# A change to a kernel

A Trainium2 kernel in raw Bass. Each change is traced through the code before it is run; then its result is given, and at the end why.

## The inputs

The reference program's inputs, by name, type and shape:

~~~text
dense_ctx: float32 [512, 16]
ids: int32 [512, 39]
tbl_0: float32 [12500, 32]
tbl_1: float32 [125000, 32]
tbl_2: float32 [1000, 32]
tbl_3: float32 [12500, 32]
tbl_4: float32 [12500, 32]
tbl_5: float32 [125000, 32]
tbl_6: float32 [1000, 32]
tbl_7: float32 [1250, 32]
tbl_8: float32 [125000, 32]
tbl_9: float32 [1000, 32]
tbl_10: float32 [1250, 32]
tbl_11: float32 [125000, 32]
tbl_12: float32 [12500, 32]
tbl_13: float32 [125000, 32]
tbl_14: float32 [12500, 32]
tbl_15: float32 [1000, 32]
tbl_16: float32 [1250, 32]
tbl_17: float32 [125000, 32]
tbl_18: float32 [1000, 32]
tbl_19: float32 [12500, 32]
tbl_20: float32 [1250, 32]
tbl_21: float32 [12500, 32]
tbl_22: float32 [1250, 32]
tbl_23: float32 [1000, 32]
tbl_24: float32 [1000, 32]
tbl_25: float32 [1000, 32]
tbl_26: float32 [12500, 32]
tbl_27: float32 [1000, 32]
tbl_28: float32 [12500, 32]
tbl_29: float32 [12500, 32]
tbl_30: float32 [1000, 32]
tbl_31: float32 [1000, 32]
tbl_32: float32 [12500, 32]
tbl_33: float32 [1250, 32]
tbl_34: float32 [1250, 32]
tbl_35: float32 [12500, 32]
tbl_36: float32 [12500, 32]
tbl_37: float32 [1000, 32]
tbl_38: float32 [12500, 32]
W_top1: float32 [757, 512]
b_top1: float32 [512]
W_top2: float32 [512, 256]
b_top2: float32 [256]
W_top3: float32 [256, 1]
L0_rec_w: float32 [32, 741, 32]
~~~

## The kernel

This version passes the check below.

~~~python
from contextlib import ExitStack
import numpy as np
import concourse.bass as bass
from concourse import mybir
ALU = mybir.AluOpType
ACT = mybir.ActivationFunctionType
F32 = mybir.dt.float32
F32R = mybir.dt.float32r
I32 = mybir.dt.int32
P = 128
F = 39
K = 32
B = 512
NCHUNK = B // P
G = P // K
NBLK = -(-F // G)
NDENSE = 16
H1, H2 = 512, 256
M1, M2 = H1 // P, H2 // P
ORDER = list(range(F))
GROUP = 3
XSLOTS = 4
WCHUNK = 14
WSLOTS = 3
ZTILES = P // G
ZM = ZTILES // G
def in_block(J):
    return min(G, F - G * J)
def make_schedule():
    groups = []
    for J in range(NBLK):
        n = in_block(J)
        src = [G * J + r for r in range(n)]
        every = list(range(G))
        whole = J - J % GROUP
        for s in src:
            for I0 in range(0, whole, GROUP):
                groups.append((J, I0, GROUP, [[(s, every)]] * GROUP))
        for I in range(whole, J):
            groups.append((J, I, 1, [[(s, every)] for s in src[:GROUP]]))
        if n > GROUP and J > whole:
            groups.append((J, whole, J - whole, [[(src[GROUP], every)]] * (J - whole)))
        s = src
        if n == 4:
            groups.append((J, J, 1, [[(s[2], [0]), (s[0], [1]), (s[1], [2, 3])], [(s[3], [0, 2])]]))
        else:
            groups.append((J, J, 1, [[(s[2], [0]), (s[0], [1]), (s[1], [2])]]))
    return groups
GROUPS = make_schedule()
NGROUP = len(GROUPS)
TILE_BASE = [0]
PASS_BASE = [0]
for _g in GROUPS:
    TILE_BASE.append(TILE_BASE[-1] + len(_g[3]))
    PASS_BASE.append(PASS_BASE[-1] + sum(len(t) for t in _g[3]))
NTILE, NPASS = TILE_BASE[-1], PASS_BASE[-1]
NZ = -(-NTILE // ZTILES)
NWCHUNK = -(-NPASS // WCHUNK)
WCOLS = WCHUNK * P
NWCOL = -(-NWCHUNK // G)
GROUP_OF_TILE = [g for g in range(NGROUP) for _ in GROUPS[g][3]]
LAST_GROUP = [max(g for g in range(NGROUP) if GROUPS[g][0] == J) for J in range(NBLK)]
FIRST_GROUP = [min(g for g in range(NGROUP) if GROUPS[g][0] == J) for J in range(NBLK)]
EARLY_Z = 4
SEL_LAG = 2
def plan():
    steps, done, summed_z = [], 0, 0
    early = None
    def sums(upto, exact):
        nonlocal done, early
        end = TILE_BASE[upto + 1] if upto >= 0 else 0
        while done < end and (exact or end - done >= G - done % G):
            n = min(G - done % G, end - done)
            steps.append(("sums", done, n))
            done += n
            if done % ZTILES == 0 or done == NTILE:
                steps.append(("z", (done - 1) // ZTILES, sum(s[0] == "sums" for s in steps)))
                if (done - 1) // ZTILES == EARLY_Z - 1:
                    early = 0
    wait = 0
    for J in range(NBLK):
        steps.append(("turn", J))
        for g in range(FIRST_GROUP[J], LAST_GROUP[J] + 1):
            steps.append(("tiles", g))
            sums(g - SEL_LAG, False)
            sums(g - XSLOTS + 1, True)
            if early is not None and early < M1:
                wait += 1
                if wait % 3 == 0:
                    steps.append(("early", early))
                    early += 1
    sums(NGROUP - 1, True)
    while early < M1:
        steps.append(("early", early))
        early += 1
    return steps
PLAN = plan()
def pair_of(a, b):
    i, j = min(a, b), max(a, b)
    return i * (2 * F - i - 1) // 2 + (j - i - 1)
def lay_out_weights(w, W_top1):
    wst = np.zeros((NWCOL, G, K, WCHUNK, G, K), w.dtype)
    w1 = np.zeros((NZ * P, H1), W_top1.dtype)
    n = 0
    for g, (J, I0, nI, tiles) in enumerate(GROUPS):
        for i, tile in enumerate(tiles):
            I = I0 + i if nI > 1 else I0
            t = TILE_BASE[g] + i
            for src, rows in tile:
                c, at = n // WCHUNK, n % WCHUNK
                for r in rows:
                    a, b = ORDER[src], ORDER[G * I + r]
                    block = w[:, pair_of(a, b), :]
                    wst[c // G, c % G, :, at, r, :] = block if a > b else block.T
                    z = (t // ZTILES) * P + (t % G) * K + (t % ZTILES // G) * G + r
                    w1[z] = W_top1[pair_of(a, b)]
                n += 1
    return wst.reshape(NWCOL, P, WCOLS), w1
def dlrm_tower(nc, tables, ids, dense_t, wst, w1, w1d, w2, columns, y):
    with ExitStack() as ctx:
        def sb(name, shape, dt=F32):
            return ctx.enter_context(nc.sbuf_tensor(name, shape, dt))
        def sem(name):
            return ctx.enter_context(nc.semaphore(name))
        ids_sb = sb("ids_sb", [P, NCHUNK * F], I32)
        ident = sb("ident", [P, P])
        sel = sb("sel", [P, ZM, K])
        gathered = sb("gathered", [P, 3, NCHUNK, P])
        eT = sb("eT", [P, NBLK, B])
        e_hi = sb("e_hi", [P, 2, B])
        e_lo = sb("e_lo", [P, 2, B])
        stack = sb("stack", [P, 2, G, B])
        w_lo = sb("w_lo", [P, NWCOL, WCOLS])
        w_hi = sb("w_hi", [P, NWCOL, WCOLS])
        wring = sb("wring", [P, WSLOTS, WCHUNK, P])
        prod = sb("prod", [P, XSLOTS, GROUP, B])
        z_sb = sb("z_sb", [P, NZ, B])
        dense_sb = sb("dense_sb", [NDENSE, B])
        w1_sb = sb("w1_sb", [P, NZ, H1])
        w1d_sb = sb("w1d_sb", [NDENSE, H1])
        w2_sb = sb("w2_sb", [P, M1, H2])
        columns_sb = sb("columns_sb", [P, M1 + 2 * M2])
        b1_sb = columns_sb[:, 0:M1]
        b2_sb = columns_sb[:, M1:M1 + M2]
        w3_sb = columns_sb[:, M1 + M2:]
        h_early = sb("h_early", [P, M1, B])
        y_sb = sb("y_sb", [1, B])
        h1_sum = [prod[:, 0, m, :] if m < GROUP else prod[:, 1, 0, :] for m in range(M1)]
        h1_sb = [prod[:, 2, m, :] if m < GROUP else prod[:, 1, 1, :] for m in range(M1)]
        h2_sb = [prod[:, 3, m, :] for m in range(M2)]
        t_ps = [ctx.enter_context(nc.psum_tensor(f"t_ps{i}", [P, GROUP, B], F32)) for i in range(2)]
        z_ps = ctx.enter_context(nc.psum_tensor("z_ps", [P, B], F32))
        side_ps = ctx.enter_context(nc.psum_tensor("side_ps", [P, B], F32))
        h1_ps = [t_ps[0][:, 0, :], t_ps[0][:, 1, :], t_ps[0][:, 2, :], t_ps[1][:, 0, :]]
        h2_ps = [t_ps[1][:, 1, :], t_ps[1][:, 2, :]]
        y_ps = side_ps[0:1, :]
        ids_in = sem("ids_in")
        w_in = [sem(f"w_in{c}") for c in range(NWCOL)]
        mlp_in = sem("mlp_in")
        consts_zero = sem("consts_zero")
        consts_made = sem("consts_made")
        pad_zeroed = sem("pad_zeroed")
        rows_in = [sem(f"rows_in{J}") for J in range(NBLK)]
        turned = sem("turned")
        eT_made = sem("eT_made")
        e_hi_made = sem("e_hi_made")
        e_lo_made = sem("e_lo_made")
        stack_in = [sem(f"stack_in{J}") for J in range(NBLK)]
        w_hi_made = sem("w_hi_made")
        w_lo_made = sem("w_lo_made")
        wring_in = [sem(f"wring_in{i}") for i in range(WSLOTS)]
        tiles_made = sem("tiles_made")
        multiplied = sem("multiplied")
        summed = sem("summed")
        z_kept = sem("z_kept")
        early_made = sem("early_made")
        early_kept = sem("early_kept")
        h1_made = sem("h1_made")
        h1_added = sem("h1_added")
        h1_kept = sem("h1_kept")
        h2_made = sem("h2_made")
        h2_kept = sem("h2_kept")
        y_made = sem("y_made")
        y_kept = sem("y_kept")
        y_out = sem("y_out")
        mlp_loads = [(w1_sb[:, :, :], w1.rearrange("(k p) n -> p k n", p=P)),
                     (w1d_sb[:, :], w1d), (dense_sb[:, :], dense_t),
                     (w2_sb[:, :, :], w2.rearrange("(k p) n -> p k n", p=P)),
                     (columns_sb[:, :], columns)]
        sums = [s for s in PLAN if s[0] == "sums"]
        sums_through = [next(i + 1 for i, s in enumerate(sums) if s[1] + s[2] >= TILE_BASE[g + 1])
                        for g in range(NGROUP)]
        chunk_last_group = [next(g for g in range(NGROUP)
                                 if PASS_BASE[g + 1] >= min(NPASS, (c + 1) * WCHUNK))
                            for c in range(NWCHUNK)]
        block = ctx.enter_context(nc.Block())
        @block.sync
        def _(sp):
            sp.dma_start(ids_sb[:, :], ids).then_inc(ids_in, 16)
            for c in range(NWCOL):
                sp.dma_start(w_lo[:, c, :], wst[c, :, :]).then_inc(w_in[c], 16)
            for dst, src in mlp_loads:
                sp.dma_start(dst, src).then_inc(mlp_in, 16)
            def fill_ring(c):
                sp.wait_ge(w_hi_made, c // G + 1)
                sp.wait_ge(w_lo_made, c // G + 1)
                if c >= WSLOTS:
                    sp.wait_ge(tiles_made, chunk_last_group[c - WSLOTS] + 1)
                q = K * (c % G)
                for i, part in enumerate((w_hi, w_lo, w_hi, w_lo)):
                    sp.dma_start(wring[K * i:K * i + K, c % WSLOTS, :, :].rearrange("p a b -> p (a b)"),
                                 part[q:q + K, c // G, :]).then_inc(wring_in[c % WSLOTS], 16)
            c = 0
            for J in range(NBLK):
                while c < NWCHUNK and (c < WSLOTS or chunk_last_group[c - WSLOTS] < FIRST_GROUP[J]):
                    fill_ring(c)
                    c += 1
                sp.wait_ge(e_lo_made, J + 1)
                if J >= 2:
                    sp.wait_ge(tiles_made, LAST_GROUP[J - 2] + 1)
                for r in range(in_block(J)):
                    for i in (2, 3):
                        sp.dma_start(stack[K * i:K * i + K, J % 2, r, :],
                                     e_lo[K * r:K * r + K, J % 2, :]).then_inc(stack_in[J], 16)
            while c < NWCHUNK:
                fill_ring(c)
                c += 1
            sp.wait_ge(y_kept, 1)
            sp.dma_start(y.rearrange("b o -> o b"), y_sb[:, :]).then_inc(y_out, 16)
            sp.wait_ge(y_out, 16)
        @block.gpsimd
        def _(pool):
            pool.memset(ident[:, :], 0.0).then_inc(consts_zero, 1)
            pool.memset(sel[:, :, :], 1.0).then_inc(consts_zero, 1)
            pool.wait_ge(consts_zero, 2)
            pool.affine_select(out=ident[:, :], in_=ident[:, :], compare_op=ALU.not_equal, fill=1.0, base=0,
                               pattern=[[-1, P]], channel_multiplier=1).then_inc(consts_made, 1)
            pool.affine_select(out=sel[:, :, :], in_=sel[:, :, :], compare_op=ALU.is_ge, fill=0.0, base=0,
                               pattern=[[P, ZM], [-K, K]], channel_multiplier=1).then_inc(consts_made, 1)
            pool.wait_ge(consts_made, 2)
            pool.affine_select(out=sel[:, :, :], in_=sel[:, :, :], compare_op=ALU.is_ge, fill=0.0, base=K - 1,
                               pattern=[[-P, ZM], [K, K]], channel_multiplier=-1).then_inc(consts_made, 1)
            pool.wait_ge(ids_in, 16)
            for J in range(NBLK):
                if J >= 3:
                    pool.wait_ge(turned, J - 2)
                for r in range(in_block(J)):
                    f = ORDER[G * J + r]
                    for b in range(NCHUNK):
                        pool.indirect_dma_start(
                            gathered[:, J % 3, b, K * r:K * r + K], None, tables[f],
                            bass.IndirectOffsetOnAxis(ap=ids_sb[:, F * b + f:F * b + f + 1], axis=0),
                        ).then_inc(rows_in[J], 16)
        @block.scalar
        def _(act):
            for c in range(NWCOL):
                act.wait_ge(w_in[c], 16)
                act.activation(w_hi[:, c, :].bitcast(F32R), w_lo[:, c, :], ACT.Copy).then_inc(w_hi_made, 1)
            for step in PLAN:
                if step[0] == "turn":
                    J = step[1]
                    n = K * in_block(J)
                    act.wait_ge(turned, J + 1)
                    act.activation(eT[0:n, J, :], side_ps[0:n, :], ACT.Copy).then_inc(eT_made, 1)
                    if J >= 2:
                        act.wait_ge(stack_in[J - 2], 16 * G * G)
                    act.activation(e_hi[0:n, J % 2, :].bitcast(F32R), side_ps[0:n, :],
                                   ACT.Copy).then_inc(e_hi_made, 1)
                    act.wait_ge(e_hi_made, J + 1)
                    if J >= 2:
                        act.wait_ge(tiles_made, LAST_GROUP[J - 2] + 1)
                    for r in range(in_block(J)):
                        for i in (0, 1):
                            act.dma_start(stack[K * i:K * i + K, J % 2, r, :],
                                          e_hi[K * r:K * r + K, J % 2, :]).then_inc(stack_in[J], 16)
                elif step[0] == "z":
                    act.wait_ge(summed, step[2])
                    act.activation(z_sb[:, step[1], :], z_ps[:, :], ACT.Copy).then_inc(z_kept, 1)
                elif step[0] == "early":
                    m = step[1]
                    if m == 0:
                        act.wait_ge(mlp_in, 16 * len(mlp_loads))
                    act.wait_ge(early_made, m + 1)
                    act.activation(h_early[:, m, :], side_ps[:, :], ACT.Identity,
                                   bias=b1_sb[:, m:m + 1]).then_inc(early_kept, 1)
            for m in range(M1):
                act.wait_ge(h1_added, m + 1)
                act.activation(h1_sb[m], h1_sum[m], ACT.Relu).then_inc(h1_kept, 1)
            for m in range(M2):
                act.wait_ge(h2_made, m + 1)
                act.activation(h2_sb[m], h2_ps[m], ACT.Relu, bias=b2_sb[:, m:m + 1]).then_inc(h2_kept, 1)
            act.wait_ge(y_made, 1)
            act.activation(y_sb[:, :], y_ps, ACT.Copy).then_inc(y_kept, 1)
        @block.vector
        def _(dve):
            last = in_block(NBLK - 1) * K
            dve.memset(eT[last:P, NBLK - 1, :], 0.0).then_inc(pad_zeroed, 1)
            for c in range(NWCOL):
                dve.wait_ge(w_hi_made, c + 1)
                dve.tensor_tensor(w_lo[:, c, :].bitcast(F32R), w_lo[:, c, :], w_hi[:, c, :],
                                  ALU.subtract).then_inc(w_lo_made, 1)
            dve.wait_ge(pad_zeroed, 1)
            for step in PLAN:
                if step[0] == "turn":
                    J = step[1]
                    n = K * in_block(J)
                    dve.wait_ge(eT_made, J + 1)
                    dve.wait_ge(e_hi_made, J + 1)
                    if J >= 2:
                        dve.wait_ge(stack_in[J - 2], 16 * G * G)
                    dve.tensor_tensor(e_lo[0:n, J % 2, :].bitcast(F32R), eT[0:n, J, :], e_hi[0:n, J % 2, :],
                                      ALU.subtract).then_inc(e_lo_made, 1)
                elif step[0] == "tiles":
                    g = step[1]
                    J, I0, nI, tiles = GROUPS[g]
                    n = len(tiles)
                    dve.wait_ge(tiles_made, g + 1)
                    if g >= XSLOTS:
                        dve.wait_ge(summed, sums_through[g - XSLOTS])
                    if nI > 1:
                        field = eT[:, I0:I0 + n, :]
                    else:
                        field = eT[:, I0:I0 + 1, :].broadcast_to([P, n, B])
                    dve.tensor_tensor(prod[:, g % XSLOTS, 0:n, :], t_ps[g % 2][:, 0:n, :], field,
                                      ALU.mult).then_inc(multiplied, 1)
            for m in range(M1):
                dve.wait_ge(h1_made, m + 1)
                dve.wait_ge(early_kept, m + 1)
                if m == 0:
                    dve.wait_ge(summed, len(sums))
                dve.tensor_tensor(h1_sum[m], h1_ps[m], h_early[:, m, :], ALU.add).then_inc(h1_added, 1)
        @block.tensor
        def _(pe):
            passes = 0
            side_used = []
            def side_free():
                if side_used:
                    pe.wait_ge(*side_used[-1])
            for step in PLAN:
                if step[0] == "turn":
                    J = step[1]
                    n = K * in_block(J)
                    if J == 0:
                        pe.wait_ge(consts_made, 3)
                    pe.wait_ge(rows_in[J], 16 * in_block(J) * NCHUNK)
                    side_free()
                    for b in range(NCHUNK):
                        mm = pe.transpose(side_ps[0:n, P * b:P * b + P], gathered[:, J % 3, b, 0:n], ident[:, :])
                    mm.then_inc(turned, 1)
                    side_used.append((e_hi_made, J + 1))
                elif step[0] == "tiles":
                    g = step[1]
                    J, I0, nI, tiles = GROUPS[g]
                    if g == FIRST_GROUP[J]:
                        pe.wait_ge(stack_in[J], 16 * in_block(J) * G)
                    if g >= 2:
                        pe.wait_ge(multiplied, g - 1)
                    for i, tile in enumerate(tiles):
                        for k, (src, _) in enumerate(tile):
                            c = passes // WCHUNK
                            if passes % WCHUNK == 0:
                                pe.wait_ge(wring_in[c % WSLOTS], 16 * G * (c // WSLOTS + 1))
                            mm = pe.matmul(t_ps[g % 2][:, i, :],
                                           wring[:, c % WSLOTS, passes % WCHUNK, :].bitcast(F32R),
                                           stack[:, J % 2, src - G * J, :].bitcast(F32R),
                                           start=(k == 0), stop=(k == len(tile) - 1))
                            passes += 1
                    mm.then_inc(tiles_made, 1)
                elif step[0] == "sums":
                    for t in range(step[1], step[1] + step[2]):
                        g = GROUP_OF_TILE[t]
                        u = t % ZTILES
                        if t == step[1] or g != GROUP_OF_TILE[t - 1]:
                            pe.wait_ge(multiplied, g + 1)
                        if u == 0 and t > 0:
                            pe.wait_ge(z_kept, t // ZTILES)
                        mm = pe.matmul(z_ps[K * (u % G):K * (u % G) + K, :], sel[:, u // G, :],
                                       prod[:, g % XSLOTS, t - TILE_BASE[g], :],
                                       start=(u < G), stop=(u >= ZTILES - G or t >= NTILE - G))
                    mm.then_inc(summed, 1)
                elif step[0] == "early":
                    m = step[1]
                    if m == 0:
                        pe.wait_ge(mlp_in, 16 * len(mlp_loads))
                        pe.wait_ge(z_kept, EARLY_Z)
                    side_free()
                    cols = slice(P * m, P * m + P)
                    pe.matmul(side_ps[:, :], w1d_sb[:, cols], dense_sb[:, :], start=True, stop=False)
                    for zb in range(EARLY_Z):
                        mm = pe.matmul(side_ps[:, :], w1_sb[:, zb, cols], z_sb[:, zb, :],
                                       start=False, stop=(zb == EARLY_Z - 1))
                    mm.then_inc(early_made, 1)
                    side_used.append((early_kept, m + 1))
            pe.wait_ge(multiplied, NGROUP)
            for m in range(M1):
                for zb in range(EARLY_Z, NZ):
                    pe.wait_ge(z_kept, zb + 1)
                    mm = pe.matmul(h1_ps[m], w1_sb[:, zb, P * m:P * m + P], z_sb[:, zb, :],
                                   start=(zb == EARLY_Z), stop=(zb == NZ - 1))
                mm.then_inc(h1_made, 1)
            for k in range(M1):
                pe.wait_ge(h1_kept, k + 1)
                for m in range(M2):
                    mm = pe.matmul(h2_ps[m], w2_sb[:, k, P * m:P * m + P], h1_sb[k],
                                   start=(k == 0), stop=(k == M1 - 1))
                    if k == M1 - 1:
                        mm.then_inc(h2_made, 1)
            side_free()
            for k in range(M2):
                pe.wait_ge(h2_kept, k + 1)
                mm = pe.matmul(y_ps, w3_sb[:, k:k + 1], h2_sb[k], start=(k == 0), stop=(k == M2 - 1))
            mm.then_inc(y_made, 1)
def kernel(**inputs):
    import concourse.bacc as bacc
    from concourse.bass_utils import run_bass_kernel_spmd
    a = {k: np.asarray(v) for k, v in inputs.items()}
    wst, w1 = lay_out_weights(a["L0_rec_w"], a["W_top1"])
    arrays = {f"tbl_{f}": np.ascontiguousarray(a[f"tbl_{f}"]) for f in range(F)}
    arrays["ids"] = np.ascontiguousarray(a["ids"].reshape(NCHUNK, P, F).transpose(1, 0, 2).reshape(P, -1))
    arrays["dense_t"] = np.ascontiguousarray(a["dense_ctx"].T)
    arrays["wst"], arrays["w1"] = wst, w1
    arrays["w1d"] = np.ascontiguousarray(a["W_top1"][F * (F - 1) // 2:])
    arrays["w2"] = np.ascontiguousarray(a["W_top2"])
    arrays["columns"] = np.concatenate(
        [a[n].reshape(-1, P).T for n in ("b_top1", "b_top2", "W_top3")], axis=1)
    nc = bacc.Bacc("TRN2", target_bir_lowering=False, num_devices=1)
    ap = {name: nc.dram_tensor(name, v.shape, mybir.dt.from_np(v.dtype), kind="ExternalInput").ap()
          for name, v in arrays.items()}
    y = nc.dram_tensor("y", (B, 1), F32, kind="ExternalOutput").ap()
    dlrm_tower(nc, [ap[f"tbl_{f}"] for f in range(F)],
               *(ap[n] for n in ("ids", "dense_t", "wst", "w1", "w1d", "w2", "columns")), y)
    r = run_bass_kernel_spmd(nc, [arrays], core_ids=[0])
    return r.results[0]["y"]
~~~

## The check

Each version is built for the chip and then run in the instruction-level simulator with its race detector on. The run must end, and the outputs must be finite and agree with the reference within bounds. A version can fail by a data race, a semaphore race, a deadlock, NaN or inf, wrong values, a read of memory that it has not written, or a refusal by the build. The simulator fills memory that was never written with NaN and refuses most reads of bytes that still belong to an earlier tile.

## Change 1, to the kernel above

~~~diff
--- before.py
+++ after.py
@@ -4,6 +4,8 @@
 from concourse import mybir
 ALU = mybir.AluOpType
 ACT = mybir.ActivationFunctionType
+BF16 = mybir.dt.bfloat16
+F16 = mybir.dt.float16
 F32 = mybir.dt.float32
 F32R = mybir.dt.float32r
 I32 = mybir.dt.int32
@@ -17,11 +19,20 @@
 NDENSE = 16
 H1, H2 = 512, 256
 M1, M2 = H1 // P, H2 // P
-ORDER = list(range(F))
+TABLE_ROWS = [12500, 125000, 1000, 12500, 12500, 125000, 1000, 1250, 125000, 1000, 1250, 125000, 12500,
+              125000, 12500, 1000, 1250, 125000, 1000, 12500, 1250, 12500, 1250, 1000, 1000, 1000, 12500,
+              1000, 12500, 12500, 1000, 1000, 12500, 1250, 1250, 12500, 12500, 1000, 12500]
+NHOT = 3
+HOT_ROWS = 1000
+NSLICE = 8
+HP = HOT_ROWS // NSLICE
+HOT_BUFS = 3
+HOT_FIELDS = [f for f in range(F) if TABLE_ROWS[f] == HOT_ROWS][:G * NHOT]
+ORDER = HOT_FIELDS + [f for f in range(F) if f not in HOT_FIELDS]
 GROUP = 3
 XSLOTS = 4
 WCHUNK = 14
-WSLOTS = 3
+WSLOTS = 2
 ZTILES = P // G
 ZM = ZTILES // G
 def in_block(J):
@@ -64,8 +75,7 @@
 EARLY_Z = 4
 SEL_LAG = 2
 def plan():
-    steps, done, summed_z = [], 0, 0
-    early = None
+    steps, done, early = [], 0, None
     def sums(upto, exact):
         nonlocal done, early
         end = TILE_BASE[upto + 1] if upto >= 0 else 0
@@ -74,21 +84,36 @@
             steps.append(("sums", done, n))
             done += n
             if done % ZTILES == 0 or done == NTILE:
-                steps.append(("z", (done - 1) // ZTILES, sum(s[0] == "sums" for s in steps)))
-                if (done - 1) // ZTILES == EARLY_Z - 1:
+                zb = (done - 1) // ZTILES
+                steps.append(("z", zb, sum(s[0] == "sums" for s in steps)))
+                if zb == EARLY_Z - 1:
                     early = 0
-    wait = 0
+    def turn(J):
+        return [("keep", J), ("halve", J)] + [("lift", J, r) for r in range(in_block(J))]
+    steps += [("ids", 0), ("split", 0), ("look", 0), ("ids", 1), ("split", 1), ("w", 0), ("look", 1)]
+    steps += turn(0)
+    steps += [("ids", 2), ("split", 2), ("w", 1), ("look", 2)]
+    steps += turn(1)
+    steps += [("w", 2), ("w", 3)]
+    coming = turn(2)
     for J in range(NBLK):
-        steps.append(("turn", J))
+        if J + 1 < NBLK and J >= 2:
+            coming += turn(J + 1)
         for g in range(FIRST_GROUP[J], LAST_GROUP[J] + 1):
+            left = LAST_GROUP[J] - g + 1
+            while coming and (left <= len(coming) or coming[0][1] <= J):
+                steps.append(coming.pop(0))
+                if left > len(coming) and not (coming and coming[0][1] <= J):
+                    break
+            if early is not None and early < M1 and not coming[:0] and g % 2 == 0 and J >= 8:
+                steps.append(("early", early))
+                early += 1
             steps.append(("tiles", g))
             sums(g - SEL_LAG, False)
             sums(g - XSLOTS + 1, True)
-            if early is not None and early < M1:
-                wait += 1
-                if wait % 3 == 0:
-                    steps.append(("early", early))
-                    early += 1
+        if J >= 1:
+            steps += coming
+            coming = []
     sums(NGROUP - 1, True)
     while early < M1:
         steps.append(("early", early))
@@ -116,7 +141,7 @@
                     w1[z] = W_top1[pair_of(a, b)]
                 n += 1
     return wst.reshape(NWCOL, P, WCOLS), w1
-def dlrm_tower(nc, tables, ids, dense_t, wst, w1, w1d, w2, columns, y):
+def dlrm_tower(nc, tables, ids, hot_ids, dense_t, wst, w1, w1d, w2, columns, y):
     with ExitStack() as ctx:
         def sb(name, shape, dt=F32):
             return ctx.enter_context(nc.sbuf_tensor(name, shape, dt))
@@ -125,26 +150,40 @@
         ids_sb = sb("ids_sb", [P, NCHUNK * F], I32)
         ident = sb("ident", [P, P])
         sel = sb("sel", [P, ZM, K])
-        gathered = sb("gathered", [P, 3, NCHUNK, P])
+        gathered = sb("gathered", [P, 2, NCHUNK, P])
         eT = sb("eT", [P, NBLK, B])
-        e_hi = sb("e_hi", [P, 2, B])
-        e_lo = sb("e_lo", [P, 2, B])
+        halves = sb("halves", [P, NCHUNK * G, 4, K])
         stack = sb("stack", [P, 2, G, B])
         w_lo = sb("w_lo", [P, NWCOL, WCOLS])
         w_hi = sb("w_hi", [P, NWCOL, WCOLS])
         wring = sb("wring", [P, WSLOTS, WCHUNK, P])
         prod = sb("prod", [P, XSLOTS, GROUP, B])
-        z_sb = sb("z_sb", [P, NZ, B])
-        dense_sb = sb("dense_sb", [NDENSE, B])
-        w1_sb = sb("w1_sb", [P, NZ, H1])
-        w1d_sb = sb("w1d_sb", [NDENSE, H1])
-        w2_sb = sb("w2_sb", [P, M1, H2])
+        hot = sb("hot", [P, HOT_BUFS, G, B], BF16)
+        slice_rows = sb("slice_rows", [P, NSLICE])
+        slice_rows_int = sb("slice_rows_int", [P, NSLICE], I32)
         columns_sb = sb("columns_sb", [P, M1 + 2 * M2])
         b1_sb = columns_sb[:, 0:M1]
         b2_sb = columns_sb[:, M1:M1 + M2]
         w3_sb = columns_sb[:, M1 + M2:]
-        h_early = sb("h_early", [P, M1, B])
         y_sb = sb("y_sb", [1, B])
+        room = sb("room", [P, (NZ + M1) * B])
+        z_sb = room[:, 0:NZ * B].rearrange("p (k b) -> p k b", k=NZ)
+        h_early = room[:, NZ * B:].rearrange("p (k b) -> p k b", k=M1)
+        ntab = NSLICE * K
+        part_cols = G * NHOT * ntab // 2
+        parts = [room[:, part_cols * i:part_cols * i + part_cols].bitcast(BF16)
+                 .rearrange("p (f c) -> p f c", f=G * NHOT) for i in range(3)]
+        mlp = sb("mlp", [P, NZ * H1 + M1 * H2 + H1 + B])
+        w1_sb = mlp[:, 0:NZ * H1].rearrange("p (k n) -> p k n", k=NZ)
+        at = NZ * H1
+        w2_sb = mlp[:, at:at + M1 * H2].rearrange("p (k n) -> p k n", k=M1)
+        at += M1 * H2
+        w1d_sb = mlp[0:NDENSE, at:at + H1]
+        dense_sb = mlp[0:NDENSE, at + H1:at + H1 + B]
+        tab = mlp[:, 0:G * NHOT * ntab].rearrange("p (f c) -> p f c", f=G * NHOT)
+        ids_half = [mlp[:, NZ * H1 + G * B // 2 * i:NZ * H1 + G * B // 2 * (i + 1)].bitcast(F16)
+                    .rearrange("p (f b) -> p f b", f=G) for i in range(2)]
+        ids_wide = [eT[:, NBLK - G * (i + 1):NBLK - G * i, :].bitcast(I32) for i in range(2)]
         h1_sum = [prod[:, 0, m, :] if m < GROUP else prod[:, 1, 0, :] for m in range(M1)]
         h1_sb = [prod[:, 2, m, :] if m < GROUP else prod[:, 1, 1, :] for m in range(M1)]
         h2_sb = [prod[:, 3, m, :] for m in range(M2)]
@@ -154,18 +193,31 @@
         h1_ps = [t_ps[0][:, 0, :], t_ps[0][:, 1, :], t_ps[0][:, 2, :], t_ps[1][:, 0, :]]
         h2_ps = [t_ps[1][:, 1, :], t_ps[1][:, 2, :]]
         y_ps = side_ps[0:1, :]
+        look_ps = [t_ps[1][:, J, :] for J in range(NHOT)]
         ids_in = sem("ids_in")
+        ids_wide_in = [sem(f"ids_wide_in{J}") for J in range(NHOT)]
+        tab_in = [sem(f"tab_in{J}") for J in range(NHOT)]
         w_in = [sem(f"w_in{c}") for c in range(NWCOL)]
         mlp_in = sem("mlp_in")
         consts_zero = sem("consts_zero")
         consts_made = sem("consts_made")
         pad_zeroed = sem("pad_zeroed")
+        rows_numbered = sem("rows_numbered")
+        rows_made = sem("rows_made")
+        ids_half_made = sem("ids_half_made")
+        part_made = sem("part_made")
+        rest_made = sem("rest_made")
+        hot_made = sem("hot_made")
+        hot_used = sem("hot_used")
         rows_in = [sem(f"rows_in{J}") for J in range(NBLK)]
         turned = sem("turned")
+        turned_back = sem("turned_back")
         eT_made = sem("eT_made")
-        e_hi_made = sem("e_hi_made")
-        e_lo_made = sem("e_lo_made")
-        stack_in = [sem(f"stack_in{J}") for J in range(NBLK)]
+        hi_made = sem("hi_made")
+        lo_made = sem("lo_made")
+        lo_copied = sem("lo_copied")
+        lifted = sem("lifted")
+        stack_made = sem("stack_made")
         w_hi_made = sem("w_hi_made")
         w_lo_made = sem("w_lo_made")
         wring_in = [sem(f"wring_in{i}") for i in range(WSLOTS)]
@@ -183,10 +235,9 @@
         y_made = sem("y_made")
         y_kept = sem("y_kept")
         y_out = sem("y_out")
-        mlp_loads = [(w1_sb[:, :, :], w1.rearrange("(k p) n -> p k n", p=P)),
-                     (w1d_sb[:, :], w1d), (dense_sb[:, :], dense_t),
-                     (w2_sb[:, :, :], w2.rearrange("(k p) n -> p k n", p=P)),
-                     (columns_sb[:, :], columns)]
+        mlp_loads = [(w1_sb, w1.rearrange("(k p) n -> p k n", p=P)),
+                     (w2_sb, w2.rearrange("(k p) n -> p k n", p=P)),
+                     (w1d_sb, w1d), (dense_sb, dense_t), (columns_sb[:, :], columns)]
         sums = [s for s in PLAN if s[0] == "sums"]
         sums_through = [next(i + 1 for i, s in enumerate(sums) if s[1] + s[2] >= TILE_BASE[g + 1])
                         for g in range(NGROUP)]
@@ -196,11 +247,14 @@
         block = ctx.enter_context(nc.Block())
         @block.sync
         def _(sp):
-            sp.dma_start(ids_sb[:, :], ids).then_inc(ids_in, 16)
-            for c in range(NWCOL):
+            def load_hot(J):
+                sp.dma_start(ids_wide[J % 2], hot_ids[J:J + 1, :, :].broadcast_to([P, G, B]))\
+                    .then_inc(ids_wide_in[J], 16)
+                for f in range(G * J, G * J + G):
+                    sp.dma_start(tab[0:HP, f, :], tables[ORDER[f]].rearrange("(p c) d -> p (c d)", c=NSLICE))\
+                        .then_inc(tab_in[J], 16)
+            def load_w(c):
                 sp.dma_start(w_lo[:, c, :], wst[c, :, :]).then_inc(w_in[c], 16)
-            for dst, src in mlp_loads:
-                sp.dma_start(dst, src).then_inc(mlp_in, 16)
             def fill_ring(c):
                 sp.wait_ge(w_hi_made, c // G + 1)
                 sp.wait_ge(w_lo_made, c // G + 1)
@@ -210,21 +264,24 @@
                 for i, part in enumerate((w_hi, w_lo, w_hi, w_lo)):
                     sp.dma_start(wring[K * i:K * i + K, c % WSLOTS, :, :].rearrange("p a b -> p (a b)"),
                                  part[q:q + K, c // G, :]).then_inc(wring_in[c % WSLOTS], 16)
-            c = 0
-            for J in range(NBLK):
-                while c < NWCHUNK and (c < WSLOTS or chunk_last_group[c - WSLOTS] < FIRST_GROUP[J]):
-                    fill_ring(c)
-                    c += 1
-                sp.wait_ge(e_lo_made, J + 1)
-                if J >= 2:
-                    sp.wait_ge(tiles_made, LAST_GROUP[J - 2] + 1)
-                for r in range(in_block(J)):
-                    for i in (2, 3):
-                        sp.dma_start(stack[K * i:K * i + K, J % 2, r, :],
-                                     e_lo[K * r:K * r + K, J % 2, :]).then_inc(stack_in[J], 16)
-            while c < NWCHUNK:
+            sp.dma_start(ids_sb[:, :], ids).then_inc(ids_in, 16)
+            load_hot(0)
+            load_w(0)
+            load_hot(1)
+            sp.wait_ge(ids_half_made, 1)
+            load_hot(2)
+            load_w(1)
+            load_w(2)
+            load_w(3)
+            fill_ring(0)
+            fill_ring(1)
+            sp.wait_ge(rest_made, 2 * NHOT)
+            sp.wait_ge(part_made, 2 * NHOT)
+            sp.wait_ge(hot_made, NHOT * NSLICE)
+            for dst, src in mlp_loads:
+                sp.dma_start(dst, src).then_inc(mlp_in, 16)
+            for c in range(WSLOTS, NWCHUNK):
                 fill_ring(c)
-                c += 1
             sp.wait_ge(y_kept, 1)
             sp.dma_start(y.rearrange("b o -> o b"), y_sb[:, :]).then_inc(y_out, 16)
             sp.wait_ge(y_out, 16)
@@ -232,6 +289,8 @@
         def _(pool):
             pool.memset(ident[:, :], 0.0).then_inc(consts_zero, 1)
             pool.memset(sel[:, :, :], 1.0).then_inc(consts_zero, 1)
+            pool.iota(slice_rows_int[:, :], pattern=[[1, NSLICE]], base=0,
+                      channel_multiplier=NSLICE).then_inc(rows_numbered, 1)
             pool.wait_ge(consts_zero, 2)
             pool.affine_select(out=ident[:, :], in_=ident[:, :], compare_op=ALU.not_equal, fill=1.0, base=0,
                                pattern=[[-1, P]], channel_multiplier=1).then_inc(consts_made, 1)
@@ -241,38 +300,89 @@
             pool.affine_select(out=sel[:, :, :], in_=sel[:, :, :], compare_op=ALU.is_ge, fill=0.0, base=K - 1,
                                pattern=[[-P, ZM], [K, K]], channel_multiplier=-1).then_inc(consts_made, 1)
             pool.wait_ge(ids_in, 16)
-            for J in range(NBLK):
-                if J >= 3:
-                    pool.wait_ge(turned, J - 2)
+            for J in range(NHOT, NBLK):
+                if J >= NHOT + 2:
+                    pool.wait_ge(turned, J - 2 - NHOT + 1)
+                    pool.wait_ge(lo_made, J - 2 + 1)
                 for r in range(in_block(J)):
                     f = ORDER[G * J + r]
                     for b in range(NCHUNK):
                         pool.indirect_dma_start(
-                            gathered[:, J % 3, b, K * r:K * r + K], None, tables[f],
+                            gathered[:, J % 2, b, K * r:K * r + K], None, tables[f],
                             bass.IndirectOffsetOnAxis(ap=ids_sb[:, F * b + f:F * b + f + 1], axis=0),
                         ).then_inc(rows_in[J], 16)
         @block.scalar
         def _(act):
-            for c in range(NWCOL):
-                act.wait_ge(w_in[c], 16)
-                act.activation(w_hi[:, c, :].bitcast(F32R), w_lo[:, c, :], ACT.Copy).then_inc(w_hi_made, 1)
+            act.wait_ge(rows_numbered, 1)
+            act.activation(slice_rows[:, :], slice_rows_int[:, :], ACT.Copy).then_inc(rows_made, 1)
+            looked_up = 0
             for step in PLAN:
-                if step[0] == "turn":
+                if step[0] == "w":
+                    c = step[1]
+                    act.wait_ge(w_in[c], 16)
+                    act.activation(w_hi[:, c, :].bitcast(F32R), w_lo[:, c, :], ACT.Copy).then_inc(w_hi_made, 1)
+                elif step[0] == "ids":
+                    J = step[1]
+                    act.wait_ge(ids_wide_in[J], 16)
+                    if J >= 2:
+                        act.wait_ge(hot_made, NSLICE * (J - 1))
+                    act.activation(ids_half[J % 2], ids_wide[J % 2], ACT.Copy).then_inc(ids_half_made, 1)
+                elif step[0] == "split":
+                    J = step[1]
+                    of = slice(G * J, G * J + G)
+                    act.wait_ge(tab_in[J], 16 * G)
+                    act.activation(parts[0][0:HP, of, :], tab[0:HP, of, :], ACT.Copy).then_inc(part_made, 1)
+                    act.wait_ge(rest_made, 2 * J + 1)
+                    act.activation(parts[1][0:HP, of, :], tab[0:HP, of, :], ACT.Copy).then_inc(part_made, 1)
+                elif step[0] == "keep":
                     J = step[1]
                     n = K * in_block(J)
-                    act.wait_ge(turned, J + 1)
-                    act.activation(eT[0:n, J, :], side_ps[0:n, :], ACT.Copy).then_inc(eT_made, 1)
-                    if J >= 2:
-                        act.wait_ge(stack_in[J - 2], 16 * G * G)
-                    act.activation(e_hi[0:n, J % 2, :].bitcast(F32R), side_ps[0:n, :],
-                                   ACT.Copy).then_inc(e_hi_made, 1)
-                    act.wait_ge(e_hi_made, J + 1)
-                    if J >= 2:
+                    if J < NHOT:
+                        act.wait_ge(hot_used, NSLICE * (J + 1))
+                        if J == 0:
+                            act.wait_ge(ids_half_made, 2)
+                        act.activation(eT[:, J, :], look_ps[J], ACT.Copy).then_inc(eT_made, 1)
+                    else:
+                        act.wait_ge(turned, J - NHOT + 1)
+                        act.activation(eT[0:n, J, :], side_ps[0:n, :], ACT.Copy).then_inc(eT_made, 1)
+                elif step[0] == "halve":
+                    J = step[1]
+                    n = in_block(J)
+                    if J > 0:
+                        act.wait_ge(lifted, G * J)
+                    if J < NHOT:
+                        act.wait_ge(turned_back, J + 1)
+                        src = side_ps[:, :].rearrange("p (s o k) -> p s o k", o=1, k=K)
+                        act.activation(halves[:, :, 0:2, :].bitcast(F32R),
+                                       src.broadcast_to([P, NCHUNK * G, 2, K]), ACT.Copy).then_inc(hi_made, 1)
+                    else:
+                        act.wait_ge(rows_in[J], 16 * n * NCHUNK)
+                        if n < G:
+                            for b in range(NCHUNK):
+                                src = gathered[:, J % 2, b, 0:K * n].rearrange("p (r o k) -> p r o k", o=1, k=K)
+                                mm = act.activation(halves[:, G * b:G * b + n, 0:2, :].bitcast(F32R),
+                                                    src.broadcast_to([P, n, 2, K]), ACT.Copy)
+                            mm.then_inc(hi_made, 1)
+                        else:
+                            src = gathered[:, J % 2, :, :].rearrange("p s (r o k) -> p (s r) o k", o=1, k=K)
+                            act.activation(halves[:, :, 0:2, :].bitcast(F32R),
+                                           src.broadcast_to([P, NCHUNK * G, 2, K]), ACT.Copy).then_inc(hi_made, 1)
+                    act.wait_ge(lo_made, J + 1)
+                    if n < G:
+                        for b in range(NCHUNK):
+                            ins = act.activation(halves[:, G * b:G * b + n, 3, :].bitcast(F32R),
+                                                 halves[:, G * b:G * b + n, 2, :], ACT.Copy)
+                        ins.then_inc(lo_copied, 1)
+                    else:
+                        act.activation(halves[:, :, 3, :].bitcast(F32R), halves[:, :, 2, :],
+                                       ACT.Copy).then_inc(lo_copied, 1)
+                elif step[0] == "lift":
+                    J, r = step[1:]
+                    act.wait_ge(lifted, G * J + r + 1)
+                    if J >= 2 and r == 0:
                         act.wait_ge(tiles_made, LAST_GROUP[J - 2] + 1)
-                    for r in range(in_block(J)):
-                        for i in (0, 1):
-                            act.dma_start(stack[K * i:K * i + K, J % 2, r, :],
-                                          e_hi[K * r:K * r + K, J % 2, :]).then_inc(stack_in[J], 16)
+                    act.activation(stack[:, J % 2, r, :].bitcast(F32R), side_ps[:, :],
+                                   ACT.Copy).then_inc(stack_made, 1)
                 elif step[0] == "z":
                     act.wait_ge(summed, step[2])
                     act.activation(z_sb[:, step[1], :], z_ps[:, :], ACT.Copy).then_inc(z_kept, 1)
@@ -293,28 +403,55 @@
             act.activation(y_sb[:, :], y_ps, ACT.Copy).then_inc(y_kept, 1)
         @block.vector
         def _(dve):
-            last = in_block(NBLK - 1) * K
-            dve.memset(eT[last:P, NBLK - 1, :], 0.0).then_inc(pad_zeroed, 1)
-            for c in range(NWCOL):
-                dve.wait_ge(w_hi_made, c + 1)
-                dve.tensor_tensor(w_lo[:, c, :].bitcast(F32R), w_lo[:, c, :], w_hi[:, c, :],
-                                  ALU.subtract).then_inc(w_lo_made, 1)
-            dve.wait_ge(pad_zeroed, 1)
             for step in PLAN:
-                if step[0] == "turn":
-                    J = step[1]
-                    n = K * in_block(J)
-                    dve.wait_ge(eT_made, J + 1)
-                    dve.wait_ge(e_hi_made, J + 1)
-                    if J >= 2:
-                        dve.wait_ge(stack_in[J - 2], 16 * G * G)
-                    dve.tensor_tensor(e_lo[0:n, J % 2, :].bitcast(F32R), eT[0:n, J, :], e_hi[0:n, J % 2, :],
-                                      ALU.subtract).then_inc(e_lo_made, 1)
+                if step[0] == "w":
+                    c = step[1]
+                    dve.wait_ge(w_hi_made, c + 1)
+                    dve.tensor_tensor(w_lo[:, c, :].bitcast(F32R), w_lo[:, c, :], w_hi[:, c, :],
+                                      ALU.subtract).then_inc(w_lo_made, 1)
+                elif step[0] == "split":
+                    J = step[1]
+                    of = slice(G * J, G * J + G)
+                    dve.wait_ge(part_made, 2 * J + 1)
+                    dve.tensor_tensor(tab[0:HP, of, :], tab[0:HP, of, :], parts[0][0:HP, of, :],
+                                      ALU.subtract).then_inc(rest_made, 1)
+                    dve.wait_ge(rest_made, 2 * J + 1)
+                    dve.wait_ge(part_made, 2 * J + 2)
+                    dve.tensor_tensor(parts[2][0:HP, of, :], tab[0:HP, of, :], parts[1][0:HP, of, :],
+                                      ALU.subtract).then_inc(rest_made, 1)
+                elif step[0] == "look":
+                    J = step[1]
+                    dve.wait_ge(rows_made, 1)
+                    dve.wait_ge(ids_half_made, J + 1)
+                    for c in range(NSLICE):
+                        n = NSLICE * J + c
+                        if n >= HOT_BUFS:
+                            dve.wait_ge(hot_used, n - HOT_BUFS + 1)
+                        dve.tensor_scalar(hot[0:HP, n % HOT_BUFS, :, :], ids_half[J % 2][0:HP, :, :],
+                                          slice_rows[0:HP, c:c + 1], None, ALU.is_equal).then_inc(hot_made, 1)
+                elif step[0] == "keep" and step[1] == NBLK - 1:
+                    dve.memset(eT[K * in_block(NBLK - 1):P, NBLK - 1, :], 0.0).then_inc(pad_zeroed, 1)
+                    dve.wait_ge(pad_zeroed, 1)
+                elif step[0] == "halve":
+                    J = step[1]
+                    n = in_block(J)
+                    dve.wait_ge(hi_made, J + 1)
+                    if J < NHOT:
+                        dve.tensor_tensor(halves[:, :, 2, :].bitcast(F32R),
+                                          side_ps[:, :].rearrange("p (s k) -> p s k", k=K),
+                                          halves[:, :, 0, :], ALU.subtract).then_inc(lo_made, 1)
+                    else:
+                        src = gathered[:, J % 2, :, 0:K * n].rearrange("p s (r k) -> p s r k", k=K)
+                        by_chunk = halves[:, :, :, :].rearrange("p (s r) i k -> p s r i k", r=G)
+                        dve.tensor_tensor(by_chunk[:, :, 0:n, 2, :].bitcast(F32R), src,
+                                          by_chunk[:, :, 0:n, 0, :], ALU.subtract).then_inc(lo_made, 1)
                 elif step[0] == "tiles":
                     g = step[1]
                     J, I0, nI, tiles = GROUPS[g]
                     n = len(tiles)
                     dve.wait_ge(tiles_made, g + 1)
+                    if g == FIRST_GROUP[J]:
+                        dve.wait_ge(eT_made, J + 1)
                     if g >= XSLOTS:
                         dve.wait_ge(summed, sums_through[g - XSLOTS])
                     if nI > 1:
@@ -337,22 +474,53 @@
                 if side_used:
                     pe.wait_ge(*side_used[-1])
             for step in PLAN:
-                if step[0] == "turn":
+                if step[0] == "look":
+                    J = step[1]
+                    pe.wait_ge(rest_made, 2 * J + 2)
+                    for c in range(NSLICE):
+                        n = NSLICE * J + c
+                        pe.wait_ge(hot_made, n + 1)
+                        for i in range(3):
+                            for r in range(G):
+                                mm = pe.matmul(look_ps[J][K * r:K * r + K, :],
+                                               parts[i][0:HP, G * J + r, K * c:K * c + K],
+                                               hot[0:HP, n % HOT_BUFS, r, :],
+                                               start=(c == 0 and i == 0), stop=(c == NSLICE - 1 and i == 2))
+                        mm.then_inc(hot_used, 1)
+                elif step[0] == "keep" and step[1] >= NHOT:
                     J = step[1]
                     n = K * in_block(J)
-                    if J == 0:
-                        pe.wait_ge(consts_made, 3)
                     pe.wait_ge(rows_in[J], 16 * in_block(J) * NCHUNK)
                     side_free()
                     for b in range(NCHUNK):
-                        mm = pe.transpose(side_ps[0:n, P * b:P * b + P], gathered[:, J % 3, b, 0:n], ident[:, :])
+                        mm = pe.transpose(side_ps[0:n, P * b:P * b + P], gathered[:, J % 2, b, 0:n], ident[:, :])
                     mm.then_inc(turned, 1)
-                    side_used.append((e_hi_made, J + 1))
+                    side_used.append((eT_made, J + 1))
+                elif step[0] == "halve" and step[1] < NHOT:
+                    J = step[1]
+                    pe.wait_ge(consts_made, 3)
+                    pe.wait_ge(eT_made, J + 1)
+                    side_free()
+                    for b in range(NCHUNK):
+                        mm = pe.transpose(side_ps[:, P * b:P * b + P], eT[:, J, P * b:P * b + P], ident[:, :])
+                    mm.then_inc(turned_back, 1)
+                    side_used.append((lo_made, J + 1))
+                elif step[0] == "lift":
+                    J, r = step[1:]
+                    pe.wait_ge(lo_copied, J + 1)
+                    side_free()
+                    for b in range(NCHUNK):
+                        mm = pe.transpose(side_ps[:, P * b:P * b + P],
+                                          halves[:, G * b + r, :, :].rearrange("p i k -> p (i k)"), ident[:, :])
+                    mm.then_inc(lifted, 1)
+                    side_used.append((stack_made, G * J + r + 1))
                 elif step[0] == "tiles":
                     g = step[1]
                     J, I0, nI, tiles = GROUPS[g]
                     if g == FIRST_GROUP[J]:
-                        pe.wait_ge(stack_in[J], 16 * in_block(J) * G)
+                        pe.wait_ge(stack_made, G * J + in_block(J))
+                    if g == 1:
+                        pe.wait_ge(eT_made, NHOT)
                     if g >= 2:
                         pe.wait_ge(multiplied, g - 1)
                     for i, tile in enumerate(tiles):
@@ -417,6 +585,7 @@
     wst, w1 = lay_out_weights(a["L0_rec_w"], a["W_top1"])
     arrays = {f"tbl_{f}": np.ascontiguousarray(a[f"tbl_{f}"]) for f in range(F)}
     arrays["ids"] = np.ascontiguousarray(a["ids"].reshape(NCHUNK, P, F).transpose(1, 0, 2).reshape(P, -1))
+    arrays["hot_ids"] = np.ascontiguousarray(a["ids"].T[HOT_FIELDS].reshape(NHOT, G, B))
     arrays["dense_t"] = np.ascontiguousarray(a["dense_ctx"].T)
     arrays["wst"], arrays["w1"] = wst, w1
     arrays["w1d"] = np.ascontiguousarray(a["W_top1"][F * (F - 1) // 2:])
@@ -428,6 +597,6 @@
           for name, v in arrays.items()}
     y = nc.dram_tensor("y", (B, 1), F32, kind="ExternalOutput").ap()
     dlrm_tower(nc, [ap[f"tbl_{f}"] for f in range(F)],
-               *(ap[n] for n in ("ids", "dense_t", "wst", "w1", "w1d", "w2", "columns")), y)
+               *(ap[n] for n in ("ids", "hot_ids", "dense_t", "wst", "w1", "w1d", "w2", "columns")), y)
     r = run_bass_kernel_spmd(nc, [arrays], core_ids=[0])
     return r.results[0]["y"]
~~~

### Trace

1. Hunks in order.
 - Constants: BF16/F16, TABLE_ROWS, the hot-field set, ORDER permuted, WSLOTS 3→2.
 - `plan()`: "turn" becomes keep/halve/lift; ids, split, look and w steps are added; a `coming` queue is interleaved with tiles.
 - Buffers: `gathered` goes to 2 slots and `halves` replaces e_hi/e_lo. `hot`, `slice_rows`, `room` (z_sb, h_early, parts) and `mlp` (weights, tab, ids_half) are new; ids_wide lies over eT and look_ps over t_ps[1].
 - Semaphores: ids_wide_in, tab_in, rows_numbered, rows_made, ids_half_made, part_made, rest_made, hot_made, hot_used, turned_back, hi/lo_made, lo_copied, lifted, stack_made.
 - sync: hot loads, delayed MLP loads, ring fills. gpsimd: iota, gathers from block 3.
 - scalar, vector, tensor: branches for the new steps. Host: `hot_ids`.

2. Sizes. Tiles: 4J+2 for J=0..8 gives 162, plus 28, so NTILE=190 and NZ=6. Passes: 180+30=210, so 15 chunks and NWCOL=4. Bytes per partition: 624+512+1024+4096+20480+8192+16384+28672+28672+14336+24576+12288+32+32+32+2048+20480+20480 = 202960. The Trainium skill's SBUF page gives about 208 KiB usable, 212992 bytes. It fits.

3. Do the overlays fit? parts take 3·1536=4608 of room's 5120 words. tab takes 12·256=3072 words, exactly NZ·H1. ids_half takes two times 1024 words from 3072 and ends at 5120, the end of mlp. ids_wide[0] is eT 6..9 and ids_wide[1] is eT 2..5. All are in bounds.

4. Are there twelve hot fields? The 1000s stand at 2, 6, 9, 15, 18, 23, 24, 25, 27, 30, 31, 37: twelve. HP=125, and "(p c) d" with c=8 puts row 8p+c in partition p, which matches iota's multiplier 8 and pattern step 1. Ids below 1000 are exact in fp16. The permuted ORDER is applied in the weights through `pair_of` and `a > b`, and in the gathers. Closed.

5. Who frees the overlays? load_hot(2) rewrites ids_wide[0] after `sp.wait_ge(ids_half_made, 1)`. ids 2 rewrites ids_half[0] after hot_made 8. Keep 0 waits for ids_half_made 2 before eT blocks 2..5 can be overwritten by keeps. MLP loads wait for rest_made 6, part_made 6 and hot_made 24, which equal the totals. z_sb overwrites parts only after `summed`, which is behind the looks in PE order; the TensorE page says matmuls complete in program order. Closed.

6. The split and look. ACT writes parts[0], DVE subtracts into tab, ACT waits `rest_made, 2 * J + 1` and writes parts[1], DVE waits part_made 2J+2 and writes parts[2]. PE waits `rest_made, 2 * J + 2`. Hot slot n%3 is rewritten after hot_used n-2. look_ps uses separate banks for J=0,1,2, and each r has its own 32-partition quadrant with one start at c=0, i=0, so the per-quadrant bit rule holds. Keep J waits for hot_used 8(J+1). Nothing blocks for J=0..2.

7. Halve and lift for J=0. PE transposes eT[:,0] back into side_ps; ACT writes halves 0,1 (hi_made 1), DVE writes half 2 (lo_made 1), ACT copies half 3 (lo_copied 1). DVE takes one PSUM and one SBUF input, which is legal. Slot 4b+r holds hi,hi,lo,lo, matching the ring's w_hi,w_lo,w_hi,w_lo. Lift (0,0): PE lifted 1, ACT stack_made 1; lift (0,1): side_free waits stack_made 1. This runs through (0,3), then block 1 in stack slot 1 up to stack_made 8, with no tiles wait since J<2.

8. Where does turn(2) stand relative to tiles 0? Block 2 reuses stack slot 0, so the plan order matters. `coming = turn(2)` has six entries: keep 2, halve 2, lift (2,0)..(2,3). At J=0, FIRST_GROUP and LAST_GROUP are both 0, so g=0 and left = 0-0+1 = 1. The loop `while coming and (left <= len(coming) or coming[0][1] <= J)` starts with 1<=6. After pops the lengths are 5, 4, 3, 2, 1; the break test `left > len(coming)` reads 1>5 ... 1>1, all false. Only the sixth pop gives 1>0 and breaks. So all six steps are appended before `steps.append(("tiles", g))` for g=0.

9. Do the waits allow that order? On ACT, lift (2,0) does `act.wait_ge(lifted, G * J + r + 1)`, that is 9, and then, as J>=2 and r==0, `act.wait_ge(tiles_made, LAST_GROUP[J - 2] + 1)`, that is tiles_made >= 1. tiles_made is incremented only by `mm.then_inc(tiles_made, 1)` in PE's tiles branch.
 PE issues lift (2,0), giving lifted 9, and appends (stack_made, 9). Its next step, lift (2,1), calls `side_free()`, which waits for stack_made >= 9. stack_made stands at 8, and the ninth increment is the ACT copy held behind tiles_made >= 1. Tiles 0 stands after lift (2,3) in PE's stream, so PE cannot reach it.

10. Can another path release the cycle? No other instruction increments stack_made or tiles_made. The sync queue's later ring fill also waits for tiles_made; DVE waits there for its tiles 0. Nothing does. The cycle is closed on every schedule.

11. Remaining places. For J=2 onwards turn(J+1) needs LAST_GROUP[J-1], already finished, so the fault is confined to block 2. The gathered slot for J=5 waits turned 1 and lo_made 4. eT's pad is zeroed at keep 9, after DVE passed ids_half_made 3. PE waits eT_made 3 before g=1 writes t_ps[1]. For n=3 the lifts stop at r=2 and stack_made reaches 39. No earlier race or illegal operand appears.

12. Weighing. The one fault is the cycle of ACT at lift (2,0) and PE at lift (2,1). It is independent of timing and is met before the first tile. The accesses before it are ordered. The forecast is a deadlock.

Verdict before the run: it deadlocks (chance of passing: 3 in 100).

### Result

The version deadlocked.

~~~text
DeadlockException: Deadlock detected!
simulate(): machine quiescent with 18 timeline(s) still parked — deadlock:
  Core 0: PE waits for ACT, ACT waits for PE.
  Core 0: PE is stuck at I-1482 (Matmult, kernel.py:513): stack_made (Sem139) is 8 and must be >= 9. ACT I-604 (Activation, kernel.py:384) would add 1, but ACT is stuck at it; 30 more instructions would add to it.
  Core 0: ACT is stuck at I-6
~~~

## Trying a fix

Steps 8 to 10 already found this: `plan()` puts all of `turn(2)` before tiles 0. PE's line has `stack_made` at 8, needing 9; ACT's copy, I-604, would add it but waits for `tiles_made`. ACT's own line is cut. Block 2 must follow tiles 0, so the loop should skip J = 0.

~~~diff
--- before.py
+++ after.py
@@ -102,5 +102,5 @@
         for g in range(FIRST_GROUP[J], LAST_GROUP[J] + 1):
             left = LAST_GROUP[J] - g + 1
-            while coming and (left <= len(coming) or coming[0][1] <= J):
+            while J > 0 and coming and (left <= len(coming) or coming[0][1] <= J):
                 steps.append(coming.pop(0))
                 if left > len(coming) and not (coming and coming[0][1] <= J):
~~~

Tiles 0 now precedes `turn(2)`. Block 1 has three groups: keep 2, halve 2 and two lifts come before tiles 1, then one lift before each of tiles 2 and 3. Keep 2 still precedes PE's `eT_made` wait at g = 1, and tiles 0 needs only `stack_made` 4. Later blocks keep their order, and no count or buffer changes. The risk is a second fault in the cold blocks or MLP phase, which the deadlock hid. Chance of passing: 88 in 100.

The patched version passed the check.

The patched version passed, which confirms the new order through all ten blocks and shows no second fault in the simulator; it was not run on a chip. The patch cures the fault with one condition. It gives up keep 2 and halve 2 before tiles 0, which the cycle did not require. Setting `coming = turn(2)` only after tiles 0 would give the same order. Its effect on time was not measured.

## Why change 1 failed

The rule comes from the code's in-order queues: a wait must not need an increment that stands, in its own queue, behind a wait for something that the waiter does only afterwards, directly or through other queues. Before the change, the step `("turn", 2)` came after all tiles of blocks 0 and 1, so the wait to reuse a stack slot always had its producer earlier in the plan. A chip would hang too, since both queues run these waits in order (not run).

The trace in hindsight. Step 8 decided it by running the pop loop with `left` 1 and finding all six steps ahead of tiles 0. Steps 9 and 10 hold as well: they placed the two waits and ruled out another source of the increments. Recounted and right: 202960 bytes, 190 tiles, 210 passes, 15 chunks and 39 lifts. The failing run stopped before any tile, so it tests none of the later claims. The patched version, with the same overlays and lift code, passed the check, which supports steps 3 to 7 and 11 in the simulator only.

To carry over. When a change moves the refill of a buffer slot ahead of the last use of the slot's earlier contents in a plan that several queues share, expand the plan by hand for the first reuse of the slot. Check that the work which frees the slot comes, in its own queue, before any wait that needs the blocked refill. A step of the refill that needs neither the slot nor the blocked write may still come earlier.
